# A change to a kernel

A Trainium2 kernel in raw Bass. Each change is traced through the code before it is run; then its result is given, and at the end why.

## The inputs

From the reference program:

~~~python
kernel_name = 'mk_seq_postln_d4_jaxref_r8_fd84b2'
~~~

The reference program's inputs, by name, type and shape:

~~~text
L0_attn_x: float32 [8, 256, 128]
L0_attn_phazor: float32 [128, 2]
L0_attn_phazor_init: float32 [128, 2]
L0_attn_last_conv_re: float32 [128]
L0_attn_last_conv_im: float32 [128]
L0_ffn_router_w: float32 [8, 128]
L0_ffn_w_gate: float32 [8, 256, 128]
L0_ffn_w_up: float32 [8, 256, 128]
L0_ffn_w_down: float32 [8, 128, 256]
L1_attn_wq: float32 [128, 128]
L1_attn_wk: float32 [128, 128]
L1_attn_wv: float32 [128, 128]
L1_attn_wo: float32 [128, 128]
L1_ffn_g1: float32 [128]
L1_ffn_g2: float32 [128]
L1_ffn_Wq: float32 [128, 128]
L1_ffn_Wkc: float32 [32, 128]
L1_ffn_Wvc: float32 [32, 128]
L1_ffn_Wo: float32 [128, 128]
L1_ffn_Wr: float32 [8, 128]
L1_ffn_expert_bias: float32 [8]
L1_ffn_sW1: float32 [128, 128]
L1_ffn_sW2: float32 [128, 128]
L1_ffn_sW3: float32 [128, 128]
L1_ffn_eW1: float32 [8, 128, 128]
L1_ffn_eW2: float32 [8, 128, 128]
L1_ffn_eW3: float32 [8, 128, 128]
L2_attn_Wq: float32 [128, 128]
L2_attn_bq: float32 [128]
L2_attn_Wk: float32 [128, 128]
L2_attn_bk: float32 [128]
L2_attn_Wv: float32 [128, 128]
L2_attn_bv: float32 [128]
L2_attn_Wo: float32 [128, 128]
L2_attn_bo: float32 [128]
L2_ffn_integration_weight: float32 [128]
L2_ffn_mu: float32 [128]
L2_ffn_router_w1: float32 [128, 32]
L2_ffn_router_b1: float32 [32]
L2_ffn_router_w2: float32 [32, 8]
L2_ffn_router_b2: float32 [8]
L2_ffn_halt_w1: float32 [128, 32]
L2_ffn_halt_b1: float32 [32]
L2_ffn_halt_w2: float32 [32, 1]
L2_ffn_halt_b2: float32 [1]
L2_ffn_expert_w1: float32 [8, 256, 64]
L2_ffn_expert_b1: float32 [8, 64]
L2_ffn_expert_w2: float32 [8, 64, 384]
L2_ffn_expert_b2: float32 [8, 384]
L2_ffn_shared_w1: float32 [256, 64]
L2_ffn_shared_b1: float32 [64]
L2_ffn_shared_w2: float32 [64, 384]
L2_ffn_shared_b2: float32 [384]
L2_ffn_shared_weight: float32 []
L2_ffn_refine_w1: float32 [128, 256]
L2_ffn_refine_b1: float32 [256]
L2_ffn_refine_w2: float32 [256, 128]
L2_ffn_refine_b2: float32 [128]
L3_attn_q_w: float32 [128, 128]
L3_attn_q_b: float32 [128]
L3_attn_k_w: float32 [128, 128]
L3_attn_k_b: float32 [128]
L3_attn_v_w: float32 [128, 128]
L3_attn_v_b: float32 [128]
L3_attn_pk_w: float32 [128, 128]
L3_attn_pk_b: float32 [128]
L3_attn_pv_w: float32 [128, 128]
L3_attn_pv_b: float32 [128]
L3_ffn_centroid: float32 [8, 128]
L3_ffn_Wg: float32 [8, 128, 342]
L3_ffn_bg: float32 [8, 342]
L3_ffn_W1: float32 [8, 128, 342]
L3_ffn_b1: float32 [8, 342]
L3_ffn_W2: float32 [8, 342, 128]
L3_ffn_b2: float32 [8, 128]
~~~

## The kernel

This version passes the check below. Parts that the changes do not touch are left out, as marked.

~~~python
from contextlib import ExitStack
import concourse.bass as bass
from concourse import mybir
ALU = mybir.AluOpType
ACT = mybir.ActivationFunctionType
F32 = mybir.dt.float32
BF16 = mybir.dt.bfloat16
U32 = mybir.dt.uint32
AX_X = mybir.AxisListType.X
D = 128
SEQ = 256
BATCH = 8
CHUNKS = 2
PER_CHUNK = 2
# ... lines 15 to 17 left out
PAD = 32
# ... lines 19 to 30 left out
CONST = dict(ident=128, ones=128, ropeC=256, ropeS=256, causal=384, window=512, own_head=4, head_rows=4,
# ... lines 32 to 53 left out
def build(nc, x_in, packs, out):
    with ExitStack() as ctx:
# ... lines 56 to 74 left out
        ident = part("const", "ident")
# ... lines 76 to 83 left out
        kt = sb("kt", [128, CHUNKS, PER_CHUNK, PAD + SEQ])
# ... lines 85 to 95 left out
        rowsum = sb("rowsum", [128, 8, 2])
        negmax = sb("negmax", [128, 8, 2])
# ... lines 98 to 102 left out
        def slot(i):
            return work[:, i, :]
        def oht(c):
            return kt[0:32, c, :, PAD:PAD + SEQ]
# ... lines 107 to 117 left out
        filled = ctx.enter_context(nc.semaphore("psum_filled"))
# ... lines 119 to 129 left out
        xt_ready = signal("xt_ready", [(s, c) for s in ("B", "C", "D1", "D2", "E", "F", "G", "H") for c in CH])
# ... lines 131 to 140 left out
        resid = signal("resid", [(s, c) for s in ("C", "D1", "E", "F", "G") for c in CH])
        roped = signal("roped", [(c, n) for c in CH for n in ("q", "qs", "k", "ks")])
        rope_sum = signal("rope_sum", [(c, n) for c in CH for n in ("q", "k")])
        v_ready = signal("v_ready", [(s, c) for s in ("C", "D1") for c in CH])
        lat_qk = signal("lat_qk", [(c, n) for c in CH for n in ("q", "k")])
        units = [("C", c, u) for c in CH for u in range(4)] + [("D1", c, u) for c in CH for u in range(8)]
        masked = signal("masked", [u for u in units if u[0] == "C"])
        maxed = signal("maxed", units)
        probs = signal("probs", units)
        probs_t = signal("probs_t", units)
        attended = signal("attended", units)
        att_t = signal("att_t", [(s, c) for s in ("C", "D1") for c in CH])
# ... lines 153 to 155 left out
        loc_masked = signal("loc_masked", lunits)
# ... lines 157 to 162 left out
        loc_own = signal("loc_own", [(c, b, h) for c in CH for b in B2 for h in range(2)])
# ... lines 164 to 166 left out
        oh_t = signal("oh_t", [(c,) for c in CH])
        slot_w = signal("slot_w", [(c, k) for c in CH for k in range(2)])
        its = [(n, c) for n in range(2) for c in CH]
        HN = ("halt", "sh", 0, 1, 2, 3)
        gelu = signal("gelu", [(n, c, h) for n, c in its for h in HN])
        picked = signal("picked", [(n, c, p, k) for n, c in its for p in range(4) for k in range(2)])
        sig = signal("sig", [(n, c, s, a) for n, c in its for s in range(3) for a in ("a", "g")])
        b_abs = signal("b_abs", [(n, c, s) for n, c in its for s in range(3)])
        b_relu = signal("b_relu", [(n, c, s) for n, c in its for s in range(3)])
        halted = signal("halted", its)
        ctrl_used = signal("ctrl_used", [(n, c, s) for n, c in its for s in range(3)])
        softp = signal("softp", [(n, c, s) for n, c in its for s in range(3)])
        stepped = signal("stepped", its)
        ref_hid = signal("ref_hid", [(c, i) for c in CH for i in range(2)])
        ref_out = signal("ref_out", [(c,) for c in CH])
        look = signal("look", [(c, n) for c in CH for n in ("q", "k", "ph", "pk")])
        look_dot = signal("look_dot", [(c, n) for c in CH for n in ("prod", "score")])
        look_v = signal("look_v", [(c, n) for c in CH for n in ("v", "vp", "pv")])
        look_s = signal("look_s", [(c, b) for c in CH for b in B2])
        look_max = signal("look_max", [(c,) for c in CH])
        look_exp = signal("look_exp", [(c,) for c in CH])
        look_a = signal("look_a", [(c,) for c in CH])
        look_at = signal("look_at", [(c, n) for c in CH for n in ("own", "prev")])
        cent = signal("cent", [(c,) for c in CH])
        we_in = signal("we_in", [(c,) for c in CH])
        we_t = signal("we_t", [(c,) for c in CH])
        b2_in = signal("b2_in", [(c,) for c in CH])
        cleared += [stored, pass_done, dve_step, act_step, pool_step, filled, landed["ffn0"], landed["ffn3"]]
        fills = {}
        def bank(*key):
            return ps[fills[key] % BANKS]
        def full(*key):
            return fills[key] + 1
        def xtv(c):
            return xt[:, c, :, PAD:PAD + SEQ]
        def seqs(ap):
            return ap.rearrange("p (b t) -> p b t", b=PER_CHUNK)
        def tiles(ap):
            return ap.rearrange("p (t d) -> p t d", t=TILES)
        FFN = {
            "B": (8, 2, 128, "ffn0"),
            "D2": (9, 1, 128, "ffn1"),
            "H": (8, 3, M3, "ffn3"),
        }
        ATT = {"C": (2, 64, "att1"), "D1": (4, 32, "lat")}
# ... lines 212 to 217 stand in the diff
            return 9 + 5 * c
        def a_v(c):
            return 10 + 5 * c
        def a_o(c):
            return 11 + 5 * c
        def a_ot(c):
            return 12 + 5 * c
        L_S, L_Q, L_V, L_O, L_OWN = 0, 8, 16, 20, 22
        batches = [(c, b) for c in CH for b in B2]
        def local_slot(c, b, j):
            return lunits.index((c, b, j)) % 8
        def local_q(c):
            return work[:, L_Q + 4 * c:L_Q + 4 * c + 4, :].rearrange("p s (n q) -> p (s n) q", q=128)
        F_EX, F_SH, F_HALT, F_CTRL, F_VEL, F_HS, F_XM, F_REF = 2, 6, 7, 8, 20, 22, 23, 2
        def halt_share(n, c):
            return spare[:] if its.index((n, c)) % 2 else slot(F_HS)
        def slot_weight(c, k):
            return slot(k) if c == 0 else nx[:, k].rearrange("p t d -> p (t d)")
        G_Q, G_PROD, G_S, G_R, G_R2, G_E, G_AT, G_V, G_PV, G_VPREV, G_APREV = 0, 2, 4, 6, 8, 10, 14, 15, 16, 17, 18
        def phrase_key(c):
            return seqs(nx[:, c].rearrange("p t d -> p (t d)"))
        H_SQ = 19
        H_WT = 20
        def wide(i):
            return work[:, i:i + 2, :].rearrange("p s n -> p (s n)")[:, 0:TILES * 160].rearrange(
                "p (t k) -> p t k", t=TILES)
        def look_e(c):
            return wide(G_E + 2 * c)
        (C_MAG, C_R, C_RM, C_UR, C_UI, C_G0R, C_G0I, C_T0, C_T1, C_SW, C_OMSW, C_RB2, C_BQM, C_SQ, C_E, C_NEG) = \
            (0, 1, 2, 3, 4, 5, 6, 7, 8, 9, 10, 11, 12, 16, 24, 25)
        block = ctx.enter_context(nc.Block())
        @block.tensor
        def _(pe):
            readers = []
            def begin(key, *drained_by):
                n = len(readers)
                if n >= BANKS:
                    for s, e in readers[n - BANKS]:
                        pe.wait_ge(s.s, s.at(*e))
                fills[key] = n
                readers.append(drained_by)
                return ps[n % BANKS]
            def turned(key, src, *drained_by):
                bk = begin(key, *drained_by)
                for t in range(TILES):
                    last = nc.tensor.transpose(bk[:, t * 128:(t + 1) * 128], src(t), ident)
                last.then_inc(filled, 1)
            def chunk_turned(s, c, norm, src):
                pe.wait_ge(normed.s, normed.at(norm, c))
                turned((s, c, "xt"), lambda t: src[:, c, t, :], (xt_ready, (s, c)))
            def whole(key, lhsT, rhs, rows, *drained_by):
                bk = begin(key, *drained_by)
                nc.tensor.matmul(seqs(bk[0:rows, :]) if len(rhs.shape) == 3 else bk[0:rows, :], lhsT, rhs,
                                 start=True, stop=True).then_inc(filled, 1)
            def by_token(key, lhsT, rhs, cols, *drained_by):
                bk = begin(key, *drained_by)
                for t in range(TILES):
                    last = nc.tensor.matmul(bk[:, t * cols:(t + 1) * cols], lhsT(t), rhs, start=True, stop=True)
                last.then_inc(filled, 1)
            def xt_tile(c):
                return lambda t: xt[:, c, t // 2, PAD + 128 * (t % 2):PAD + 128 * (t % 2) + 128]
            def experts(s, c):
                n_e, nf, rows, pack = FFN[s]
                gate, up, down = part(pack, "gate"), part(pack, "up"), part(pack, "down")
                def down_product(e):
                    j = (e + 1) * nf - 1
                    bk = begin((s, c, "down", e), (mixed, (s, c, e)))
                    pe.wait_ge(hidden.s, hidden.at(s, c, j))
                    for t in range(TILES):
                        for f in range(nf):
                            last = nc.tensor.matmul(
                                bk[:, t * 128:(t + 1) * 128],
                                hid[0:rows, (e * nf + f) % RING_H, t * 128:(t + 1) * 128],
                                down[0:rows, (e * nf + f) * 128:(e * nf + f + 1) * 128],
                                start=(f == 0), stop=(f == nf - 1))
                    last.then_inc(filled, 1)
                pe.wait_ge(landed[pack], 16)
                for e in range(n_e):
                    for f in range(nf):
                        j = e * nf + f
                        whole((s, c, "gate", j), gate[:, j * rows:(j + 1) * rows], xtv(c), rows,
                              (silu, (s, c, j)))
                        whole((s, c, "up", j), up[:, j * rows:(j + 1) * rows], xtv(c), rows,
                              (hidden, (s, c, j)))
                    if e >= 1:
                        down_product(e - 1)
                down_product(n_e - 1)
# ... lines 305 to 340 stand in the diff
                    n = units.index((s, c, u)) % 3
                    v = slot(a_v(c))
                    vt = v[:, 0:TILES * heads * hd // (4 if s == "D1" else 1)].rearrange("p (t d) -> p t d", t=TILES)
                    pt = slot(A_PT[n])
                    vc = slice(h * hd, (h + 1) * hd) if s == "C" else slice(0, 32)
                    bk = begin((s, c, "av", u), (attended, (s, c, u)))
                    pe.wait_ge(probs_t.s, probs_t.at(s, c, u))
                    blocks = [(0, 0), (1, 0), (1, 1)] if s == "C" else [(0, 0), (0, 1), (1, 0), (1, 1)]
                    for i, (qt, key) in enumerate(blocks):
                        first = i == 0 or blocks[i - 1][0] != qt
                        end = i == len(blocks) - 1 or blocks[i + 1][0] != qt
# ... lines 352 to 362 stand in the diff
                values(*todo[-1])
                for c in CH:
                    ov = tiles(slot(a_o(c)))
                    pe.wait_ge(attended.s, attended.at(s, c, PER_CHUNK * heads - 1))
                    turned((s, c, "ot"), lambda t: ov[:, t, :], (att_t, (s, c)))
                for c in CH:
                    ot = slot(a_ot(c))
                    bk = begin((s, c, "proj"), (resid, (s, c)))
                    pe.wait_ge(att_t.s, att_t.at(s, c))
                    for t in range(TILES):
                        last = nc.tensor.matmul(bk[:, t * 128:(t + 1) * 128], ot[:, t * 128:(t + 1) * 128],
                                                part(pack, "o"), start=True, stop=True)
                    last.then_inc(filled, 1)
            def local_projections(c):
                wt = "att2"
                whole(("E", c, "q"), part(wt, "q"), xtv(c), 128, (loc_qk, (c, "q")))
                whole(("E", c, "k"), part(wt, "k"), xtv(c), 128, (loc_qk, (c, "k")))
                for b in B2:
                    bk = begin(("E", c, "v", b), (loc_v, (c, b)))
                    for i in range(4):
                        for h in range(2):
                            last = nc.tensor.matmul(bk[64 * h:64 * h + 64, i * 128:(i + 1) * 128],
                                                    xt[:, c, b, 64 * i + 32 * h:64 * i + 32 * h + 64],
# ... lines 386 to 400 stand in the diff
                    for i in range(4):
                        last = nc.tensor.transpose(bk[:, i * 128:(i + 1) * 128],
                                                   slot(L_S + local_slot(c, b, j))[:, i * 128:(i + 1) * 128], ident)
                    last.then_inc(filled, 1)
                def values(c, b):
# ... lines 406 to 421 stand in the diff
                    pe.wait_ge(loc_out.s, loc_out.at(c, 1, 1))
                    for t in range(TILES):
# ... lines 424 to 434 stand in the diff
                        turn_probs(*cb, j)
                projection(0)
                values(*batches[-1])
                projection(1)
            def dynamics_router(c):
                whole(("F", c, "ro"), part("dyn", "ro_w1"), xtv(c), 32, (ro_hid, (c,)))
                rh = hid[:, c, :]
                pe.wait_ge(ro_hid.s, ro_hid.at(c))
                by_token(("F", c, "logits"), lambda t: rh[0:32, t * 128:(t + 1) * 128],
                         part("dyn", "ro_w2")[0:32, :], E8, (logits, ("F", c)))
                pe.wait_ge(oh_ready.s, oh_ready.at(c))
                bk = begin(("F", c, "oht"), (oh_t, (c,)))
                for t in range(TILES):
                    last = nc.tensor.transpose(bk[0:32, t * 128:(t + 1) * 128],
                                               oh[:, t].rearrange("p k e -> p (k e)"), ident)
                last.then_inc(filled, 1)
                pe.wait_ge(oh_t.s, oh_t.at(c))
                pick = part("const", "pick_weight")
                for k in range(2):
                    whole(("F", c, "wb", k), pick[0:32, k * 128:(k + 1) * 128], oht(c), 128,
                          (slot_w, (c, k)))
            def dynamics_step(n, c):
                state = [(xtv(c), 0)] + ([(seqs(slot(F_VEL + c)), 1)] if n else [])
                if n:
                    pe.wait_ge(stepped.s, stepped.at(n - 1, c))
                for h in HN:
                    bk = begin(("F", n, c, h), (gelu, (n, c, h)))
                    rows = 32 if h == "halt" else 64 if h == "sh" else 128
                    for src, half in state[:1] if h == "halt" else state:
                        if h == "halt":
                            lhs = part("dyn", "ha_w1")
                        elif h == "sh":
                            lhs = part("dyn", "sh_w1")[:, half * 64:(half + 1) * 64]
                        else:
                            lhs = part("dyn", "ex_w1")[:, (half * 4 + h) * 128:(half * 4 + h + 1) * 128]
                        last = nc.tensor.matmul(seqs(bk[0:rows, :]), lhs, src, start=(half == 0),
                                                stop=(h == "halt" or half == len(state) - 1))
                    last.then_inc(filled, 1)
                for h in range(4):
                    for k in range(2):
                        whole(("F", n, c, "pick", h, k), slot_b[:, (k * 4 + h) * 128:(k * 4 + h + 1) * 128],
                              ohb[:, c, :], 128, (picked, (n, c, h, k)))
                pe.wait_ge(gelu.s, gelu.at(n, c, "sh"))
                whole(("F", n, c, "halted"), part("dyn", "ha_w2")[0:32, :], slot(F_HALT)[0:32, :], 128,
                      (halted, (n, c)))
                for s in range(3):
                    for a in ("a", "g", "b"):
                        i = "abg".index(a)
# ... lines 483 to 489 left out
                        bk = begin(key, *done)
# ... lines 491 to 499 left out
            def refine(c):
# ... lines 501 to 504 left out
                bk = begin(("F", c, "refined"), (ref_out, (c,)))
# ... lines 506 to 513 left out
            def look_queries(c):
# ... lines 515 to 517 left out
                bk = begin(("G", c, "ph"), (look, (c, "ph")))
# ... lines 519 to 524 left out
            def look_values(c):
                wt = "att3"
                by_token(("G", c, "v"), xt_tile(c), part(wt, "v"), 128, (look_v, (c, "v")))
                bk = begin(("G", c, "vp"), (look_v, (c, "vp")))
# ... lines 529 to 537 left out
                for b in B2:
                    bk = begin(("G", c, "score", b), (look_s, (c, b)))
                    for i in range(2):
                        last = nc.tensor.matmul(bk[:, i * 160:(i + 1) * 160],
                                                qt[:, b * 256 + i * 128:b * 256 + (i + 1) * 128],
                                                kt[:, c, b, 128 * i:128 * i + 160], start=True, stop=True)
                    last.then_inc(filled, 1)
            def look_back(c):
                pe.wait_ge(look_dot.s, look_dot.at(c, "prod"))
                prod = slot(G_PROD)
                by_token(("G", c, "dot"), lambda t: prod[:, t * 128:(t + 1) * 128],
                         part("const", "ones")[:, 0:1], 1, (look_dot, (c, "score")))
                pe.wait_ge(look_a.s, look_a.at(c))
                av = look_e(c)
                turned(("G", c, "own"), lambda t: av[:, t, 32:160], (look_at, (c, "own")))
                bk = begin(("G", c, "prev"), (look_at, (c, "prev")))
                for t in range(TILES):
                    last = nc.tensor.transpose(bk[0:32, t * 128:(t + 1) * 128], av[:, t, 0:32], ident)
                last.then_inc(filled, 1)
                bk = begin(("G", c, "av"), (resid, ("G", c)))
# ... lines 558 to 566 left out
            def distance_logits(c):
                bk = begin(("H", c, "cent"), (cent, (c,)))
# ... lines 569 to 573 left out
            with pe.Fori(0, PASSES) as p:
# ... lines 575 to 586 left out
                for c in CH:
                    chunk_turned("C", c, "b", x)
                    pe.wait_ge(xt_ready.s, xt_ready.at("C", c))
                    pe.wait_ge(landed["att1"], 16)
                    for name in ("q", "qs", "k", "ks"):
                        whole(("C", c, name), part("att1", name), xtv(c), 128, (roped, (c, name)))
                    by_token(("C", c, "v"), xt_tile(c), part("att1", "v"), 128, (v_ready, ("C", c)))
                attention("C")
# ... lines 595 to 606 left out
                for c in CH:
                    chunk_turned("E", c, "d", x)
                    pe.wait_ge(xt_ready.s, xt_ready.at("E", c))
# ... lines 610 to 632 left out
                for c in CH:
# ... lines 634 to 638 left out
                    bk = begin(("H", c, "wt"), (we_t, (c,)))
                    pe.wait_ge(we_in.s, we_in.at(c))
                    for t in range(TILES):
                        last = nc.tensor.transpose(bk[0:E8, t * 128:(t + 1) * 128], dense[:, c, t, :], ident)
                    last.then_inc(filled, 1)
                    bk = begin(("H", c, "b2"), (b2_in, (c,)))
# ... lines 645 to 651 left out
        def _(dve):
# ... lines 653 to 667 left out
            V.memset(kt[:], 0.0)
# ... lines 669 to 779 left out
            def softmax_out(s, c):
                dve.wait_ge(exp_out.s, exp_out.at(s, c))
                ex, pr = small3(S_EO), small3(S_P)
                step(V.tensor_reduce(small1(S_M), ex, AX_X, ALU.add))
                step(V.reciprocal(small1(S_A), small1(S_M)))
                step(V.tensor_tensor(pr, ex, spread(small1(S_A), 2, E8), ALU.mult))
                return pr
# ... lines 787 to 868 left out
                            router[j](c)
                        dve.wait_ge(filled, full(s, c, "up", j))
                        dve.wait_ge(silu.s, silu.at(s, c, j))
                        if j >= RING_H:
                            dve.wait_ge(filled, full(s, c, "down", (j - RING_H) // nf))
                        o, u, g = hid[0:rows, j % RING_H, :], bank(s, c, "up", j)[0:rows, :], \
                            gate_act[0:rows, j % RING_S, :]
                        if s == "H":
                            V.scalar_tensor_tensor(o, u, col("b1", j, rows), g, ALU.add,
                                                   ALU.mult).then_inc(hidden.s, 1)
                        else:
                            V.tensor_tensor(o, u, g, ALU.mult).then_inc(hidden.s, 1)
                    if e >= 1:
                        add_expert(e - 1)
                add_expert(n_e - 1)
                dve.wait_ge(mixed.s, mixed.at(s, c, n_e - 1))
            def attention(s):
                heads, hd, pack = ATT[s]
                todo = [u[1:] for u in units if u[0] == s]
                scale = 1.0 if s == "C" else float(1.0 / hd ** 0.5)
                def maxima(c, u):
                    n = units.index((s, c, u))
                    bk = bank(s, c, "score", u)
                    dve.wait_ge(filled, full(s, c, "score", u))
                    nm = negmax[:, n % 8, :]
                    if s == "C":
                        sm = slot(A_S[n % 3])
                        if n >= 3:
                            dve.wait_ge(probs.s, probs.at(*units[n - 3]))
                        V.tensor_tensor(sm[:, 0:384], bk[:, 0:384], part("const", "causal"),
                                        ALU.add).then_inc(masked.s, 1)
                        dve.wait_ge(masked.s, masked.at(s, c, u))
                        V.tensor_reduce(nm[:, 0:1], sm[:, 0:128], AX_X, ALU.max, negate=True)
                        V.tensor_reduce(nm[:, 1:2], sm[:, 128:384], AX_X, ALU.max,
                                        negate=True).then_inc(maxed.s, 1)
                    else:
                        step(V.tensor_reduce(nm, bk[:].rearrange("p (i k) -> p i k", i=2), AX_X, ALU.max,
                                             negate=True))
                        V.tensor_scalar(nm, nm, scale, None, ALU.mult).then_inc(maxed.s, 1)
                def normalise(c, u):
                    n = units.index((s, c, u))
                    b, h = divmod(u, heads)
                    dve.wait_ge(probs.s, probs.at(s, c, u))
                    step(V.reciprocal(rowsum[:, n % 8, :], rowsum[:, n % 8, :]))
                    dve.wait_ge(filled, full(s, c, "av", u))
# ... lines 914 to 924 stand in the diff
                V.tensor_tensor(x[:, c], tiles(bank(s, c, "proj")[:]), x[:, c], ALU.add).then_inc(resid.s, 1)
                dve.wait_ge(resid.s, resid.at(s, c))
                if bias is not None:
                    step(V.tensor_tensor(x[:, c], x[:, c], spread(bias, 1, TILES), ALU.add))
            def x_tiles(c):
                return lambda t: x[:, c, t, :]
            def local_values(c):
                for b in B2:
                    dve.wait_ge(filled, full("E", c, "v", b))
                    V.tensor_tensor(tiles(slot(L_V + 2 * c + b)), tiles(bank("E", c, "v", b)[:]),
                                    spread(part("rows", "bv"), 1, 4), ALU.add).then_inc(loc_v.s, 1)
            def local_attention():
                def maxima(u):
                    i = lunits.index(u)
                    s8 = slot(L_S + i % 8)
                    dve.wait_ge(filled, full("E", u[0], "score", *u[1:]))
                    if i >= 8:
                        q = lunits[i - 8]
                        dve.wait_ge(filled, full("E", q[0], "pt", *q[1:]))
                    V.scalar_tensor_tensor(s8, bank("E", u[0], "score", *u[1:])[:], float(1.0 / 8 ** 0.5),
                                           part("const", "window"), ALU.mult, ALU.add).then_inc(loc_masked.s, 1)
                    dve.wait_ge(loc_masked.s, loc_masked.at(*u))
                    V.tensor_reduce(lsm[:, i % 8, 0, :], s8.rearrange("p (n k) -> p n k", n=8), AX_X,
                                    ALU.max).then_inc(loc_max.s, 1)
                def sums(u):
                    i = lunits.index(u) % 8
                    dve.wait_ge(loc_exp.s, loc_exp.at(*u))
                    step(V.tensor_reduce(lsm[:, i, 1, :], slot(L_S + i).rearrange("p (n k) -> p n k", n=8),
                                         AX_X, ALU.add))
                    V.reciprocal(lsm[:, i, 1, :], lsm[:, i, 1, :]).then_inc(loc_inv.s, 1)
                def gather(c, b):
                    own, o = slot(L_OWN), slot(L_O + c).rearrange("p (b i h q) -> p b i h q", b=2, i=4, h=2)
                    for half in range(2):
                        dve.wait_ge(filled, full("E", c, "av", b, half))
                        v = own.rearrange("p (i h q) -> p i h q", i=4, h=4)
                        V.tensor_tensor(v, bank("E", c, "av", b, half).rearrange("p (i h q) -> p i h q", i=4, h=4),
                                        spread(spread(part("const", "own_head"), 1, 4), 3, 32),
                                        ALU.mult).then_inc(loc_own.s, 1)
                        dve.wait_ge(loc_own.s, loc_own.at(c, b, half))
                        V.tensor_reduce(o[:, b, :, half, :], v.rearrange("p i h q -> p i q h"), AX_X,
                                        ALU.add).then_inc(loc_out.s, 1)
                        dve.wait_ge(loc_out.s, loc_out.at(c, b, half))
                def finish(c):
                    add_projection("E", c, part("rows", "bo"))
                    norm("e", c, x_tiles(c))
                for j in range(4):
                    maxima((*batches[0], j))
                for i, cb in enumerate(batches):
                    for j in range(4 if i + 1 < len(batches) else 0):
                        maxima((*batches[i + 1], j))
                    for j in range(4):
                        sums((*cb, j))
                    if i >= 1:
                        gather(*batches[i - 1])
                finish(0)
                gather(*batches[-1])
# ... lines 981 to 1041 left out
            def look_back(c):
# ... lines 1043 to 1054 left out
                for b in B2:
                    dve.wait_ge(filled, full("G", c, "score", b))
                    V.scalar_tensor_tensor(s4[:, 2 * b:2 * b + 2, :].rearrange("p t k -> p (t k)"),
                                           bank("G", c, "score", b)[:, 0:320], scale, part("const", "band"),
# ... lines 1059 to 1070 left out
                dve.wait_ge(look_dot.s, look_dot.at(c, "score"))
# ... lines 1072 to 1096 left out
                dve.wait_ge(filled, full("G", c, "av"))
                for t in range(TILES):
                    last = V.scalar_tensor_tensor(x[:, c, t, :], bank("G", c, "av")[:, t * 128:(t + 1) * 128],
# ... lines 1100 to 1102 left out
            with dve.Fori(0, PASSES) as p:
# ... lines 1104 to 1130 left out
                for c in CH:
                    q, k = seqs(slot(a_q(c))), seqs(slot(a_k(c)))
                    for name, dst, tab in (("q", slot(a_q(c)), "ropeC"), ("qs", slot(A_T1), "ropeS"),
                                           ("k", slot(a_k(c)), "ropeC"), ("ks", slot(A_T2), "ropeS")):
                        dve.wait_ge(filled, full("C", c, name))
                        if c == 1 and name in ("qs", "ks"):
                            dve.wait_ge(rope_sum.s, rope_sum.at(0, name[0]))
                        V.tensor_tensor(seqs(dst), seqs(bank("C", c, name)[:]),
                                        spread(part("const", tab), 1, 2), ALU.mult).then_inc(roped.s, 1)
                attention("C")
                for c in CH:
                    add_projection("C", c)
# ... lines 1143 to 1183 left out
                    norm("h", c, x_tiles(c))
                dve.sem_inc(pass_done, 1)
        @block.scalar
        def _(act):
            A = nc.scalar
            count = [0]
            def step(ins):
                ins.then_inc(act_step, 1)
                count[0] += 1
                act.wait_ge(act_step, count[0])
            def col(name, i=0, rows=128):
                return part("cols", name)[0:rows, i:i + 1]
            def cc(i):
                return sc[:, i:i + 1]
            for name in ("att1", "ffn1", "att2", "dyn", "att3"):
                act.dma_start(w[name][:], packs[name]).then_inc(landed[name], 16)
            act.wait_ge(setup_done, 1)
            A.activation(cc(C_SW), col("sw"), ACT.Sigmoid).then_inc(setup_act, 1)
            act.wait_ge(setup_done, 2)
            def turned(s, c, gain=None):
                act.wait_ge(filled, full(s, c, "xt"))
                src = seqs(bank(s, c, "xt")[:])
                if gain is None:
                    A.activation(xtv(c), src, ACT.Copy).then_inc(xt_ready.s, 1)
                else:
                    A.activation(xtv(c), src, ACT.Copy, scale=gain).then_inc(xt_ready.s, 1)
            def small_exp(s, c, cols):
                act.wait_ge(exp_in.s, exp_in.at(s, c))
                A.activation(small[:, 11, 0:cols], small[:, 10, 0:cols], ACT.Exp).then_inc(exp_out.s, 1)
            def experts(s, c, routers):
                n_e, nf, rows, pack = FFN[s]
                for j in range(n_e * nf):
                    act.wait_ge(filled, full(s, c, "gate", j))
                    if j >= RING_S:
                        act.wait_ge(hidden.s, hidden.at(s, c, j - RING_S))
                    src, dst = bank(s, c, "gate", j)[0:rows, :], gate_act[0:rows, j % RING_S, :]
                    if s == "H":
                        A.activation(dst, src, ACT.Silu, bias=col("bg", j, rows)).then_inc(silu.s, 1)
                    else:
                        A.activation(dst, src, ACT.Silu).then_inc(silu.s, 1)
                    if j in routers:
                        small_exp(routers[j][0], c, routers[j][1])
            def attention(s):
                heads, hd, pack = ATT[s]
                todo = [u[1:] for u in units if u[0] == s]
# ... lines 1229 to 1240 stand in the diff
                        src, cuts, scale = bank(s, c, "score", u), ((0, 256), (256, 512)), float(hd ** -0.5)
                    for i, (lo, hi) in enumerate(cuts):
                        last = A.activation(pr[:, lo:hi], src[:, lo:hi], ACT.Exp, bias=nm[:, i:i + 1], scale=scale,
                                            accum_out=rs[:, i:i + 1])
                    last.then_inc(probs.s, 1)
                def turned_probs(c, u):
                    n = units.index((s, c, u))
                    act.wait_ge(filled, full(s, c, "pt", u))
                    if n >= 3:
                        q = units[n - 3]
# ... lines 1251 to 1261 stand in the diff
                    A.copy(slot(a_ot(c)), bank(s, c, "ot")[:]).then_inc(att_t.s, 1)
            def local_projections(c):
                q4 = local_q(c).rearrange("p n (h q) -> p n h q", h=4)
                act.wait_ge(filled, full("E", c, "q"))
                src = bank("E", c, "q")[:].rearrange("p (n q) -> p n q", q=32)
                for h in range(4):
                    last = A.activation(q4[:, :, h, :], src, ACT.Identity, bias=cc(C_BQM + h),
                                        scale=part("const", "head_rows")[:, h:h + 1])
                last.then_inc(loc_qk.s, 1)
                act.wait_ge(filled, full("E", c, "k"))
                A.activation(kt[:, c, :, PAD:PAD + SEQ], seqs(bank("E", c, "k")[:]), ACT.Identity,
                             bias=col("bk")).then_inc(loc_qk.s, 1)
            def local_attention():
                def exponentials(c, b):
                    for j in range(4):
                        s8 = slot(L_S + local_slot(c, b, j))
                        act.wait_ge(loc_shift.s, loc_shift.at(c, b, j))
                        A.activation(s8, s8, ACT.Exp).then_inc(loc_exp.s, 1)
                exponentials(*batches[0])
                for i, (c, b) in enumerate(batches):
                    if i + 1 < len(batches):
                        exponentials(*batches[i + 1])
                    for j in range(4):
                        act.wait_ge(filled, full("E", c, "pt", b, j))
                        if i >= 2:
                            act.wait_ge(filled, full("E", batches[i - 2][0], "av", batches[i - 2][1], 1))
                        A.copy(hid[:, local_slot(c, b, j), :], bank("E", c, "pt", b, j)[:]).then_inc(loc_pt.s, 1)
            def dynamics_router(c):
                act.wait_ge(filled, full("F", c, "ro"))
                A.activation(hid[0:32, c, :], bank("F", c, "ro")[0:32, :], ACT.Gelu,
                             bias=col("ro_b1", 0, 32)).then_inc(ro_hid.s, 1)
                small_exp("F", c, TILES * E8)
                act.wait_ge(filled, full("F", c, "oht"))
                A.copy(oht(c), seqs(bank("F", c, "oht")[0:32, :]))
                A.copy(ohb[:, c, :], bank("F", c, "oht")[0:32, :]).then_inc(oh_t.s, 1)
                for k in range(2):
                    act.wait_ge(filled, full("F", c, "wb", k))
                    A.activation(slot_weight(c, k), bank("F", c, "wb", k)[:], ACT.Copy,
                                 scale=cc(C_OMSW)).then_inc(slot_w.s, 1)
            def dynamics_hidden(n, c):
                i = its.index((n, c))
                if i:
                    act.wait_ge(picked.s, picked.at(*its[i - 1], 3, 1))
                    act.wait_ge(filled, full("F", *its[i - 1], "ctrl", 2, "b"))
                for h in HN:
# ... lines 1307 to 1313 left out
            def dynamics_gates(n, c):
                i = its.index((n, c))
# ... lines 1316 to 1345 left out
            def look_queries(c):
# ... lines 1347 to 1349 left out
                A.activation(kt[:, c, :, PAD:PAD + SEQ], seqs(bank("G", c, "k")[:]), ACT.Identity,
# ... lines 1351 to 1367 left out
            with act.Fori(0, PASSES) as p:
# ... lines 1369 to 1373 left out
                for c in CH:
                    turned("C", c)
                    act.wait_ge(filled, full("C", c, "v"))
                    A.copy(slot(a_v(c)), bank("C", c, "v")[:]).then_inc(v_ready.s, 1)
                attention("C")
# ... lines 1379 to 1389 left out
                for c in CH:
                    turned("E", c)
# ... lines 1392 to 1417 left out
        def _(pool):
# ... lines 1419 to 1447 left out
            def local_attention():
# ... lines 1449 to 1458 left out
                shift(*batches[0])
                for i, cb in enumerate(batches):
                    if i + 1 < len(batches):
                        shift(*batches[i + 1])
# ... lines 1463 to 1518 left out
def constants():
# ... lines 1520 to 1522 left out
    t["ident"][r, r] = 1
# ... lines 1524 to 1574 left out
        bk=column(f("L2_attn_bk")), q_b=column(f("L3_attn_q_b")), k_b=column(f("L3_attn_k_b")),
# ... lines 1576 to 1635 left out
~~~

## The check

Each version is built for the chip and then run in the instruction-level simulator with its race detector on. The run must end, and the outputs must be finite and agree with the reference within bounds. A version can fail by a data race, a semaphore race, a deadlock, NaN or inf, wrong values, a read of memory that it has not written, or a refusal by the build. The simulator fills memory that was never written with NaN and refuses most reads of bytes that still belong to an earlier tile. The race detector takes semaphore waits and drains, with what follows from them, as order. Queue order serves between TensorE's matmuls and transposes, except in the row-tile case below; on another engine it does not order a compute instruction's write after an earlier compute instruction's read, whatever the distance. It also counts as data races, when nothing orders them, two engines on one PSUM bank and 32-partition quadrant, reads included; two matmuls from different row tiles of one tiling mode into one bank and quadrant; and two Pool instructions in which different Q7 cores both read or both write the same 16 partitions, the cores being counted from each operand's start partition. A wait on an engine's compute instruction covers its earlier compute instructions. Most reads of SBUF or PSUM bytes last written under another tensor's name are refused, padding included.

## Change 1, to the kernel above

~~~diff
--- before.py
+++ after.py
@@ -212,6 +212,8 @@
         A_S, A_P, A_PT = (0, 1, 20), (2, 3, 21), (4, 5, 22)
         A_T1, A_T2 = 6, 7
         A_Y = 18
+        def prob(s, n):
+            return slot(A_P[n % 3]) if s == "C" else slot((A_P + A_S)[n % 6])
         def a_q(c):
             return 8 + 5 * c
         def a_k(c):
@@ -305,36 +307,34 @@
             def attention(s):
                 heads, hd, pack = ATT[s]
                 todo = [u[1:] for u in units if u[0] == s]
-                def scores(c, u):
-                    b, h = divmod(u, heads)
+                def scores(c, b):
                     q, k = slot(a_q(c)), slot(a_k(c))
-                    if u == 0:
+                    us = [b * heads + h for h in range(heads)]
+                    if b == 0:
                         pe.wait_ge(v_ready.s, v_ready.at(s, c))
                         if s == "C":
                             pe.wait_ge(rope_sum.s, rope_sum.at(c, "k"))
                         else:
                             pe.wait_ge(lat_qk.s, lat_qk.at(c, "k"))
-                    r = slice(h * hd, (h + 1) * hd)
-                    drained = (masked, (s, c, u)) if s == "C" else (probs, (s, c, u))
-                    bk = begin((s, c, "score", u), drained)
-                    if s == "C":
-                        nc.tensor.matmul(bk[:, 0:128], q[r, b * 256:b * 256 + 128],
-                                         k[r, b * 256:b * 256 + 128], start=True, stop=True)
-                        last = nc.tensor.matmul(bk[:, 128:384], q[r, b * 256 + 128:b * 256 + 256],
-                                                k[r, b * 256:b * 256 + 256], start=True, stop=True)
-                    else:
-                        for i in range(2):
-                            last = nc.tensor.matmul(bk[:, i * 256:(i + 1) * 256],
+                    bks = [begin((s, c, "score", u), (masked, (s, c, u)) if s == "C" else (probs, (s, c, u)))
+                           for u in us]
+                    for i in range(2):
+                        keys = 128 * (i + 1) if s == "C" else 256
+                        at = 128 * i if s == "C" else 256 * i
+                        for h in range(heads):
+                            r = slice(h * hd, (h + 1) * hd)
+                            last = nc.tensor.matmul(bks[h][:, at:at + keys],
                                                     q[r, b * 256 + i * 128:b * 256 + i * 128 + 128],
-                                                    k[r, b * 256:b * 256 + 256], start=True, stop=True)
-                    last.then_inc(filled, 1)
+                                                    k[r, b * 256:b * 256 + keys], start=True, stop=True)
+                            if i == 1:
+                                last.then_inc(filled, 1)
                 def turn_probs(c, u):
-                    n = units.index((s, c, u)) % 3
+                    n = units.index((s, c, u))
                     bk = begin((s, c, "pt", u), (probs_t, (s, c, u)))
                     pe.wait_ge(probs.s, probs.at(s, c, u))
                     for i in range(3 if s == "C" else 4):
                         last = nc.tensor.transpose(bk[:, i * 128:(i + 1) * 128],
-                                                   slot(A_P[n])[:, i * 128:(i + 1) * 128], ident)
+                                                   prob(s, n)[:, i * 128:(i + 1) * 128], ident)
                     last.then_inc(filled, 1)
                 def values(c, u):
                     b, h = divmod(u, heads)
@@ -352,11 +352,10 @@
                         last = nc.tensor.matmul(bk[:, qt * hd:(qt + 1) * hd], pt[:, i * 128:(i + 1) * 128],
                                                 vt[:, 2 * b + key, vc], start=first, stop=end)
                     last.then_inc(filled, 1)
-                scores(*todo[0])
-                scores(*todo[1])
+                scores(*batches[0])
                 for i, cu in enumerate(todo):
-                    if i + 2 < len(todo):
-                        scores(*todo[i + 2])
+                    if i % heads == 0 and i // heads + 1 < len(batches):
+                        scores(*batches[i // heads + 1])
                     turn_probs(*cu)
                     if i >= 1:
                         values(*todo[i - 1])
@@ -386,15 +385,17 @@
                                                     part(wt, "v"), start=True, stop=True)
                     last.then_inc(filled, 1)
             def local_attention():
-                def scores(c, b, j):
-                    bk = begin(("E", c, "score", b, j), (loc_masked, (c, b, j)))
+                def scores(c, b):
+                    bks = [begin(("E", c, "score", b, j), (loc_masked, (c, b, j))) for j in range(4)]
                     q4 = local_q(c)
                     pe.wait_ge(loc_qk.s, loc_qk.at(c, "k"))
-                    r = slice(32 * j, 32 * j + 32)
                     for n in range(8):
-                        last = nc.tensor.matmul(bk[:, n * 64:(n + 1) * 64], q4[r, 8 * b + n, :],
-                                                kt[r, c, b, 32 * n:32 * n + 64], start=True, stop=True)
-                    last.then_inc(filled, 1)
+                        for j in range(4):
+                            r = slice(32 * j, 32 * j + 32)
+                            last = nc.tensor.matmul(bks[j][:, n * 64:(n + 1) * 64], q4[r, 8 * b + n, :],
+                                                    kt[r, c, b, 32 * n:32 * n + 64], start=True, stop=True)
+                            if n == 7:
+                                last.then_inc(filled, 1)
                 def turn_probs(c, b, j):
                     bk = begin(("E", c, "pt", b, j), (loc_pt, (c, b, j)))
                     pe.wait_ge(loc_p.s, loc_p.at(c, b, j))
@@ -406,16 +407,17 @@
                     vw = tiles(slot(L_V + 2 * c + b))
                     pe.wait_ge(loc_pt.s, loc_pt.at(c, b, 3))
                     pe.wait_ge(loc_v.s, loc_v.at(c, b))
-                    for half in range(2):
-                        bk = begin(("E", c, "av", b, half), (loc_own, (c, b, half)))
-                        r = slice(64 * half, 64 * half + 64)
-                        for j in range(4):
-                            for i in range(4):
-                                last = nc.tensor.matmul(bk[32 * j:32 * j + 32, i * 128:(i + 1) * 128],
+                    bks = [begin(("E", c, "av", b, half), (loc_own, (c, b, half))) for half in range(2)]
+                    for i in range(4):
+                        for half in range(2):
+                            r = slice(64 * half, 64 * half + 64)
+                            for j in range(4):
+                                last = nc.tensor.matmul(bks[half][32 * j:32 * j + 32, i * 128:(i + 1) * 128],
                                                         vw[r, i, 32 * j:32 * j + 32],
                                                         hid[r, local_slot(c, b, j), i * 128:(i + 1) * 128],
                                                         start=True, stop=True)
-                        last.then_inc(filled, 1)
+                            if i == 3:
+                                last.then_inc(filled, 1)
                 def projection(c):
                     ot = slot(L_O + c)
                     bk = begin(("E", c, "proj"), (resid, ("E", c)))
@@ -424,11 +426,10 @@
                         last = nc.tensor.matmul(bk[:, t * 128:(t + 1) * 128], ot[:, t * 128:(t + 1) * 128],
                                                 part("att2", "o"), start=True, stop=True)
                     last.then_inc(filled, 1)
-                for j in range(4):
-                    scores(*batches[0], j)
+                scores(*batches[0])
                 for i, cb in enumerate(batches):
-                    for j in range(4 if i + 1 < len(batches) else 0):
-                        scores(*batches[i + 1], j)
+                    if i + 1 < len(batches):
+                        scores(*batches[i + 1])
                     if i >= 1:
                         values(*batches[i - 1])
                     for j in range(4):
@@ -914,11 +915,12 @@
                     o = tiles(slot(a_o(c)))[:, 2 * b:2 * b + 2, h * hd:(h + 1) * hd]
                     V.tensor_tensor(o, bank(s, c, "av", u)[:, 0:2 * hd].rearrange("p (i d) -> p i d", i=2),
                                     spread(rowsum[:, n % 8, :], 2, hd), ALU.mult).then_inc(attended.s, 1)
+                lag = 3 if s == "C" else 4
                 for i, cu in enumerate(todo):
                     maxima(*cu)
-                    if i >= 3:
-                        normalise(*todo[i - 3])
-                for cu in todo[-3:]:
+                    if i >= lag:
+                        normalise(*todo[i - lag])
+                for cu in todo[-lag:]:
                     normalise(*cu)
             def add_projection(s, c, bias=None):
                 dve.wait_ge(filled, full(s, c, "proj"))
@@ -1229,12 +1231,12 @@
                 def exponentials(c, u):
                     n = units.index((s, c, u))
                     act.wait_ge(maxed.s, maxed.at(s, c, u))
-                    if n >= 3:
-                        q = units[n - 3]
+                    if n >= (3 if s == "C" else 6):
+                        q = units[n - (3 if s == "C" else 6)]
                         act.wait_ge(filled, full(q[0], q[1], "pt", q[2]))
                     if n >= 8:
                         act.wait_ge(attended.s, attended.at(*units[n - 8]))
-                    pr, nm, rs = slot(A_P[n % 3]), negmax[:, n % 8, :], rowsum[:, n % 8, :]
+                    pr, nm, rs = prob(s, n), negmax[:, n % 8, :], rowsum[:, n % 8, :]
                     if s == "C":
                         src, cuts, scale = slot(A_S[n % 3]), ((0, 128), (128, 384)), 1.0
                     else:
@@ -1251,11 +1253,12 @@
                         act.wait_ge(filled, full(q[0], q[1], "av", q[2]))
                     cols = 384 if s == "C" else 512
                     A.copy(slot(A_PT[n % 3])[:, 0:cols], bank(s, c, "pt", u)[:, 0:cols]).then_inc(probs_t.s, 1)
-                exponentials(*todo[0])
-                exponentials(*todo[1])
+                lead = 2 if s == "C" else 4
+                for cu in todo[:lead]:
+                    exponentials(*cu)
                 for i, cu in enumerate(todo):
-                    if i + 2 < len(todo):
-                        exponentials(*todo[i + 2])
+                    if i + lead < len(todo):
+                        exponentials(*todo[i + lead])
                     turned_probs(*cu)
                 for c in CH:
                     act.wait_ge(filled, full(s, c, "ot"))
~~~

### Trace

1. Inventory.
   - Helper `prob(s, n)`: C keeps `A_P[n % 3]` (work slots 2, 3, 21). D1 gets `(A_P + A_S)[n % 6]` (2, 3, 21, 0, 1, 20).
   - PE `scores(c, b)`: opens one PSUM bank per head, then interleaves the heads; `filled` rises at `i == 1`.
   - PE `turn_probs`: reads `prob(s, n)`.
   - PE attention loop: a batch of scores is issued every `heads` units.
   - PE local `scores`: four banks opened first, loops n then j.
   - PE local `values`: two banks opened first, loops i, half, j.
   - PE local loop: batch calls.
   - DVE: `lag` is 3 for C and 4 for D1.
   - ACT `exponentials`: waits on the transpose 6 units back for D1, writes `prob`.
   - ACT loop: `lead` is 2 for C, 4 for D1.

2. Do the interleaved matmuls meet in a bank across row tiles? C heads use rows 0-63 and 64-127; D1 heads use 32-row strips. Head h writes `bks[h]`, and consecutive begins take consecutive entries of `ps[n % BANKS]`. The Trainium skill's PSUM page forbids different row tiles in one bank and quadrant at once; distinct banks stay clear of that. Local scores likewise put strip j in `bks[j]`, and local values put row half 0 and 1 in two banks, with the j blocks being column tiles.

3. Does `filled` still name the right bank? In `scores`, begins run h = 0, 1, ... and the `i == 1` increments also run h = 0, 1, .... Local scores increment at n = 7 for j = 0..3, and local values at i = 3 for half 0, then 1, after each half's own j loop. Every count matches `full`, and the TensorE page says matmuls complete in program order.

4. Are the D1 probability slots free when ACT first writes them? The first D1 unit has n = 8, slot 21, last used by C unit 5. The new wait names only unit 2, but ACT's own `turned_probs` waited on `filled` for every C transpose through unit 7. Slot 0 at n = 9 was a C mask buffer, read by ACT at C unit 6; PE waited on that `probs` before the transpose ACT waited for. DVE's reduction of it precedes `maxed`, also waited for. From n = 14 the same slot is protected by the transpose of n - 6. These orders close; the stage lines between C and D1 are left out.

5. Rings of eight: `rowsum[n % 8]` keeps ACT's wait on `attended` of n - 8. For `negmax`, DVE at maxima(n) has already done normalise(n - 5), which waited on `probs` of that unit, so n - 8 is covered.

6. Can C still progress? Relative fills: s0, s1 = 0, 1; s2, s3 = 2, 3; pt0 4; pt1 5; av0 6; s4, s5 = 7, 8; pt2 9; av1 10; pt3 11; av2 12; s6, s7 = 13, 14; pt4 15; av3 16. The score banks are drained by `masked`, which DVE makes in maxima. With eight banks, av3 needs masked of unit 5, and normalise(3) comes at i = 6, after maxima(5). s7 needs `attended` of unit 0, made at i = 3. No cycle there.

7. D1 has 16 units and four heads, and its score banks are drained later: `(probs, (s, c, u))`. The value of `BANKS` is left out. D1 scores fill 512 fp32 columns, one 2 KiB bank each, and the PSUM page gives eight banks, so `BANKS` is at most 8. Numbering fills from D1's first score:
   - s0-s3: 0-3; i = 0: s4-s7: 4-7, pt0: 8.
   - i = 1: pt1 9, av0 10; i = 2: pt2 11, av1 12; i = 3: pt3 13, av2 14.
   - i = 4: s8-s11: 15-18, pt4 19, av3 20.
   - i = 5: pt5 21, av4 22; i = 6: pt6 23, av5 24; i = 7: pt7 25, av6 26.
   - i = 8: s12-s15: 27-30, and so on.

8. First window. av2 (fill 14) waits on the reader of fill 6, `probs` of unit 6. DVE does maxima(6) at i = 6 before normalise(2), so ACT can exponentiate unit 6. s8 (15) needs probs of unit 7; maxima(7) needs only normalise(2) first. s9, s10, s11 need probs_t of 0 and 1 and attended of 0, all available. This window drains.

9. Second window. Does every av find its older bank drained? pt6 (23) needs probs of 8, av5 (24) probs of 9, pt7 (25) probs of 10. DVE order is maxima(8), normalise(4), maxima(9), normalise(5), maxima(10), normalise(6), maxima(11). normalise(5) needs av5, which needs probs of 9, and maxima(9) was already issued. pt7 needs probs of 10; maxima(10) follows normalise(5), so that arrives as well.

10. av6 is fill 26, so `for s, e in readers[n - BANKS]` takes fill 18, which is s11, drained by `probs` of unit 11. That is ACT's `exponentials(11)`, which waits on `maxed` of unit 11. DVE reaches maxima(11) at i = 11, after normalise(6) at i = 10. normalise(6) executes `dve.wait_ge(filled, full(s, c, "av", u))`, so it waits for av6. PE waits for ACT, ACT for DVE, DVE for PE. The first window escaped because i = 0 issues no value product, so av2 met unit 6, four ahead; here av6 meets unit 11, five ahead, and lag 4 allows only four.

11. Would another legal `BANKS` break it? With 7, fill 25 (pt7) waits on fill 18, and av6 still follows it in PE's queue: the same cycle. Fewer banks put the wait earlier still, ahead of av6.

12. Local attention: the begin sequence is as before, only hoisted. For the final values (fills 39, 40) the readers are 31 (loc_pt) and 32 (loc_own of the previous batch's half 0), produced by an earlier gather. No new cycle appears there.

13. Weighing: bank pairing, counts and slot reuse close. The wait cycle in D1 at av6, probs 11, maxima 11 depends on no timing, and occurs in the first pass before any output. The forecast is a deadlock.

Verdict before the run: it deadlocks (chance of passing: 4 in 100).

### Result

The version deadlocked.

~~~text
DeadlockException: Deadlock detected!
simulate(): machine quiescent with 21 timeline(s) still parked — deadlock:
  core 0 I-3302: parked on SemWait { wait: SyncWait { sync_type: semaphore, id: 122, ant_name: Some("psum_filled"), wait_mode: sem_ge_imm, wait_value: Some(161), wait_reg: None }, receive_overhead_ns: 7 }
  core 0 I-5194: parked on SemWait { wait: SyncWait { sync_type: semaphore, id: 143, ant_name: Some("maxed"), wait_mode: sem_ge_imm, wait_value: Some(20), wait_reg: None }, receive_overhead_ns: 4 }
  core 0 I-5899: parked on SemWait { wait: SyncWait { sync_type: semaphore, id: 127, ant_name: Some("power_in"), wait_mode: sem_ge_imm, wait_value: Some(9), wait_reg: None }, receive_overhead_ns: 35 }
[cut]
~~~

## Trying a fix

Step 10 found it. The `maxed` wait for 20 is `exponentials(11)` of D1: 8 C units plus 12. The `psum_filled` wait for 161 is likely `normalise(6)` on av6; the cut message shows no PE wait. `lag` must be 5, so `maxima(11)` precedes `normalise(6)`.

~~~diff
--- before.py
+++ after.py
@@ -916,5 +916,5 @@
                     V.tensor_tensor(o, bank(s, c, "av", u)[:, 0:2 * hd].rearrange("p (i d) -> p i d", i=2),
                                     spread(rowsum[:, n % 8, :], 2, hd), ALU.mult).then_inc(attended.s, 1)
-                lag = 3 if s == "C" else 4
+                lag = 3 if s == "C" else 5
                 for i, cu in enumerate(todo):
                     maxima(*cu)
~~~

With lag 5, av6 meets probs of unit 11 and av10 meets probs of unit 15, both after maxima already issued. s11 needs attended of 0, and s15 attended of 4, made at i = 5 and 9, before their maxima. `exponentials(8)` needs attended of 0, also ready. The rings of eight still hold, since maxima(n) follows normalise(n - 6). The remaining risk is a hidden race in left-out stages or another `BANKS`; a pass is expected. Chance of passing: 86 in 100.

The patched version passed the check.

The run confirms that lag 5 frees D1 under the check; the patched version was not run on a chip. The patch cures the cycle and keeps the whole change; each D1 `normalise` up to unit 10 comes one unit later. "`lag` must be 5" is too strict: by the same count lag 6 also closes. The cause reads 161 as "likely", since the earlier fills are partly left out. `rowsum` holds by ACT's wait on `attended`.

## Why change 1 failed

The rule is in the code: `begin` waits for the reader of the fill `BANKS` earlier, and each engine runs its waits in order. `BANKS` is not printed; the arithmetic takes 8, from the eight banks of the Trainium skill's PSUM page.

In the kernel before change 1 scores came one unit at a time: av u met score u+1 at the furthest (av2 is fill 12, s3 fill 4), inside lag 3.

The cycle consists of semaphore waits in the program, so a chip would hang too.

The trace in hindsight. The forecast was right, and step 10 decided it.

Step 11 is false in "the same cycle": with 7 banks av2, fill 14, would already wait on fill 7, s7, hence on `probs` of unit 7, while `normalise` of unit 2 precedes `maxima` of unit 7. That cycle closes at av2.

Steps 6 to 12 rest on the left-out `BANKS`; step 4 rests partly on left-out lines between C and D1. The patched version passes with the interleaved row tiles, slot reuse and local attention unchanged, which settles the doubt of step 4 in the simulator. The pass alone does not settle `BANKS`; the first message rules out 7: with 7 banks and lag 4, ACT would have parked on `maxed` 16, for unit 7.

To carry over. When matmuls that fill PSUM banks are issued in larger batches, recount for each later fill which unit's reader must drain its bank, and check that the consumer engine reaches that unit before it waits on the fill. Do this past the first batch: here the distance grew from four to five.
